# A change to a kernel

A Trainium2 kernel in raw Bass. Each change is traced through the code before it is run; then its result is given, and at the end why.

## The inputs

The reference program's inputs, by name, type and shape:

~~~text
L0_attn_x: float32 [16, 512, 128]
L0_attn_W_in: float32 [128, 512]
L0_attn_W_xp: float32 [256, 129]
L0_attn_W_B: float32 [64, 256]
L0_attn_W_C: float32 [64, 256]
L0_attn_W_out: float32 [256, 128]
L0_attn_D: float32 [256]
L0_attn_A_log: float32 []
L0_ffn_Wg: float32 [8, 128]
L0_ffn_ln_scale: float32 [8, 128]
L0_ffn_ln_bias: float32 [8, 128]
L0_ffn_W1: float32 [8, 128, 32]
L0_ffn_b1: float32 [8, 32]
L0_ffn_W2: float32 [8, 32, 128]
L0_ffn_b2: float32 [8, 128]
L1_attn_Wq: float32 [1024, 128]
L1_attn_Wk: float32 [1024, 128]
L1_attn_Wv: float32 [128, 128]
L1_attn_Wdl: float32 [192, 128]
L1_attn_Wdt: float32 [16, 128]
L1_attn_Wout: float32 [128, 128]
L1_attn_A_log: float32 [16]
L1_attn_dt_bias: float32 [16]
L1_attn_Lp: float32 [16, 12]
L1_attn_ln_g: float32 [128]
L1_attn_ln_b: float32 [128]
L1_ffn_wf: float32 [128, 128]
L1_ffn_uf: float32 [128, 128]
L1_ffn_bf: float32 [128]
L1_ffn_wi: float32 [128, 128]
L1_ffn_ui: float32 [128, 128]
L1_ffn_bi: float32 [128]
L1_ffn_wc: float32 [128, 128]
L1_ffn_uc: float32 [128, 128]
L1_ffn_bc: float32 [128]
L1_ffn_wo: float32 [128, 128]
L1_ffn_uo: float32 [128, 128]
L1_ffn_bo: float32 [128]
L1_ffn_in_c: float32 [128]
~~~

## The kernel

This version passes the check below. Parts that the changes do not touch are left out, as marked.

~~~python
import numpy as np
B, T, D = 16, 512, 128
TILES = T // 128
INNER, STATE = 256, 64
E, HID = 8, 32
H, HS, HD = 16, 64, 8
LEVELS = 10
CHUNK = 32
NODES = 32
EPS = 1e-5
BIG = 1e30
def _weight_columns():
# ... lines 13 to 27 left out
    for name, width in columns.items():
# ... lines 29 to 31 left out
def build(nc, x, weights, consts, out):
# ... lines 33 to 39 left out
    with ExitStack() as ctx:
# ... lines 41 to 49 left out
        def w(name, a=0, b=None, rows=128):
            at, width = wat[name]
            t = W if at < kept else gx
            at -= 0 if at < kept else kept
            return t[0:rows, at + a:at + (width if b is None else b)]
# ... lines 55 to 60 stand in the diff
        Mdelta = sb("Mdelta", 128)
        G = sb("G", H * 128)
        GT = sb("GT", H * 128)
# ... lines 64 to 67 left out
        b2_b = sb("b2_b", D, bf16, 32)
        ones = sb("ones", T, fp32, 16)
        xin = sb("xin", T)
# ... lines 71 to 73 left out
        xn = sb("xn", T)
        xh = sb("xh", T)
        xnT = sb("xnT", T)
        xhT = sb("xhT", T)
        sp0 = sb("sp0", T)
        decay0 = sb("decay0", T)
        xi = sb("xi", 2 * T)
        y = sb("y", 2 * T)
        th = sb("th", 2 * T)
        gelu = sb("gelu", 2 * T)
# ... lines 84 to 89 left out
        x1 = sb("x1", T)
# ... lines 91 to 94 left out
        mv2 = sb("mv2", TILES * 2)
        sm2 = sb("sm2", 2 * TILES)
# ... lines 97 to 109 left out
        gx = sb("gx", H * T)
# ... lines 111 to 122 left out
        lvs = sb("lvs", 128)
        cell = sb("cell", T)
        hx_dram = nc.dram_tensor("hx_scratch", (B, 128, T), fp32, kind="Internal").ap()
# ... lines 126 to 131 stand in the diff
            x_loaded st0_ready mv0_ready ln0_steps r0_ready vr_steps q0_ready rr_ready xn_ready xh_ready
            xnT_ps xhT_ps xnT_ready xhT_ready logit_ps top1_steps ohT_ready delta_ps sp0_steps delta_ready decay0_ready
            xi0_ps xi1_ps xi0_ready xi1_ready b0_ps b1_ps bx0_ready bx1_ready h0_ready h1_ready
            c0_ps c1_ps ch0_ready ch1_ready yd0_ready yd1_ready z0_ps z1_ps th0_ready th1_ready
            sz0_ready sz1_ready y0_ready y1_ready u0_ps u1_ps g0_ready g1_ready out0_ps x1_ready
            st1_ready mv1_ready ln1_ready r1_ready xn1_ready x1T_ps x1T_ready vdw_ps vdw_ready hx_stored
            lam_steps lam_ready dt_in dt_act dt_steps g_ready gT_ps cgC_ready cgT_ps cgt_ready cgc_ps
            lev_diff lev_neg e4_ready alpha_steps beta_ready vp_ready r_ps r_copied m_ps m_copied
            gx_ps gx_copied cgrow_ready diff_ready diff_min decay_ready nodes_ready nodesT_ready self_ready
# ... lines 141 to 152 stand in the diff
            return ap.broadcast_to(shape)
        def head_bank(h):
            return P1[(2 + h) % 5] if h < 4 else P1[(3, 4, 0)[(h - 4) % 3]]
        block = ctx.enter_context(nc.Block())
        def schedule(eng, stages, before, after):
            before()
            stages(None, 0)
            stages(0, 1)
            with eng.Fori(1, B - 1) as i:
                stages(i, i + 1)
            stages(B - 1, None)
            after()
        @block.sync
        def _(sp):
            def before():
                sp.dma_start(W[:, :], weights[:, 0:kept]).then_inc(R["loaded"], 16)
                sp.dma_start(gx[:, 0:wwidth - kept], weights[:, kept:wwidth]).then_inc(R["loaded"], 16)
                sp.dma_start(K[:, :], consts).then_inc(R["loaded"], 16)
            def load_x(j):
                if later(j):
                    sp.wait_ge(R["x1_ready"], j)
                src = x[j:j + 1] if isinstance(j, int) else x[bass.ds(j, 1)]
                sp.dma_start(view(xin[:, :], "p (a k d) -> p a k d", a=1, d=D),
                             view(src, "a (k p) d -> p a k d", p=128)).then_inc(R["x_loaded"], 16)
            def row(dram, b):
                return view(dram[b:b + 1] if isinstance(b, int) else dram[bass.ds(b, 1)], "a p n -> p (a n)")
            def store_hx(i):
                sp.wait_ge(R["vdw_ready"], 4 * i + 4)
                sp.dma_start(view(row(hx_dram, i), "p (k d) -> p k d", d=D),
                             view(vdw[:, :], "p (k c) -> p k c", k=TILES)[:, :, 304:432]).then_inc(R["hx_stored"], 16)
            def store_res(i):
                sp.wait_ge(R["res_ready"], i + 1)
                sp.dma_start(row(res_dram, i), res[:, :]).then_inc(R["res_stored"], 16)
            def stages(i, j):
                if j is not None:
                    load_x(j)
                if i is not None:
                    if later(i):
# ... lines 191 to 213 stand in the diff
            def before():
                pe.wait_ge(R["loaded"], 48)
                for n, half in enumerate(("B", "C")):
                    rows = slice(64 * n, 64 * n + 64)
                    for q in range(2):
                        mm = pe.matmul(P0[n][:, 256 * q:256 * q + 256],
                                       w("WxpT", 128 * q, 128 * q + 128)[rows, :], w("WBC")[rows, :],
                                       start=True, stop=True)
                mm.then_inc(R["setup_ps"], 1)
                for e in range(E):
                    mm = pe.matmul(P1[0][32 * (e % 4):32 * (e % 4) + 32, e // 4:e // 4 + 1],
                                   w("W1", HID * e, HID * e + HID), w("lnb", e, e + 1), start=True, stop=True)
                mm.then_inc(R["setup_ps"], 1)
                for q in range(2):
                    mm = pe.matmul(P1[1][:, 0:128], w("WinT", 128 * q, 128 * q + 128),
                                   spread(w("wdelta", q, q + 1), [128, 128]), start=(q == 0), stop=(q == 1))
                mm.then_inc(R["setup_ps"], 1)
                pe.wait_ge(R["setup_ev"], 2)
                for n in range(2):
                    for q in range(2):
                        mm = pe.matmul(P1[2][:, 256 * n:256 * n + 256], w("WinT", 128 * q, 128 * q + 128),
                                       tile(xi, n, 512)[:, 256 * q:256 * q + 256], start=(q == 0), stop=(q == 1))
                mm.then_inc(R["setup_ps"], 1)
                for g in range(4):
                    for n, (lhs, rhs) in enumerate(((WQ, WK), (WK, WQ))):
# ... lines 239 to 241 left out
                        for a in range(4):
                            h = 4 * g + a
                            rows, cols = slice(0, HS), slice(D * h, D * h + D)
                            mm = pe.matmul(bank[:, 128 * a:128 * a + 128], lhs[rows, cols], rhs[rows, cols],
                                           start=True, stop=True)
                        mm.then_inc(R["setup_ps"], 1)
                pe.wait_ge(R["setup_done"], 3)
            def turn_x(j):
                if not isinstance(j, int):
                    pe.wait_ge(R["tf_ready"], j - 1)
# ... lines 252 to 254 left out
                for n in range(TILES):
                    mm = pe.transpose(tile(P0[0], n), tile(xn, n), ident)
                mm.then_inc(R["xnT_ps"], 1)
# ... lines 258 to 262 left out
                for n in range(TILES):
                    mm = pe.transpose(tile(P0[1], n), tile(xh, n), ident)
                mm.then_inc(R["xhT_ps"], 1)
            def logits(j):
                if not isinstance(j, int):
                    pe.wait_ge(R["tg_ready"], j - 1)
                elif j == 1:
                    pe.wait_ge(R["x1_ready"], 1)
                pe.wait_ge(R["xnT_ready"], j + 1)
                pe.matmul(P0[2][0:32, :], w("WgT"), xnT[:, :], start=True, stop=True).then_inc(R["logit_ps"], 1)
                pe.matmul(P0[0][:, :], Mdelta[:, :], xnT[:, :], start=True, stop=True).then_inc(R["delta_ps"], 1)
            def project(j, bank, free, value, lhs, done):
                pe.wait_ge(R[free], value)
                pe.matmul(P0[bank][:, :], lhs, xnT[:, :], start=True, stop=True).then_inc(R[done], 1)
# ... lines 277 to 300 left out
            def out0(j):
# ... lines 302 to 304 left out
                for n in range(TILES):
# ... lines 306 to 310 left out
                    mm = pe.matmul(o, oh_b[0:24, t], b2_b[0:24, :], start=False, stop=True)
                mm.then_inc(R["out0_ps"], 1)
            def turn_x1(j):
                if later(j):
                    pe.wait_ge(R["lev_ready"], 4 * j)
                pe.wait_ge(R["xn1_ready"], j + 1)
                for n in range(TILES):
                    mm = pe.transpose(tile(P1[0], n), tile(xn1, n), ident)
                mm.then_inc(R["x1T_ps"], 1)
            def values(j):
                pe.wait_ge(R["x1T_ready"], j + 1)
                for n, free in enumerate(("dlam_ready", "ym_ready", "yt_ready", "x1T_ready")):
                    if n < 3 and later(j):
                        pe.wait_ge(R[free], 4 * j)
                    pe.matmul(P1[(2 + n) % 5][:, 0:VDW], tile(x1T, n), w("Wvdw"), start=True, stop=True)\
                        .then_inc(R["vdw_ps"], 1)
            def heads(i, a, b):
                for h in range(a, b):
                    if h < 4:
                        pe.wait_ge(R["vdw_ready"], 4 * i + h + 1)
                    else:
                        pe.wait_ge(R["gx_copied"], 16 * i + h - 2)
                    pe.matmul(head_bank(h)[:, :], tile(G, h), x1T[:, :], start=True, stop=True).then_inc(R["gx_ps"], 1)
            def gates_to_rows(i):
# ... lines 335 to 337 left out
                for n in range(TILES):
                    mm = pe.transpose(P1[1][0:16, 128 * n:128 * n + 128],
                                      dts[:, 576 + 16 * n:576 + 16 * n + 16], ident)
                mm.then_inc(R["gT_ps"], 1)
            def sums_to_tokens(i):
                pe.wait_ge(R["loaded"], 48)
                pe.wait_ge(R["cgC_ready"], i + 1)
                for n in range(TILES):
                    mm = pe.transpose(P1[2][:, 16 * n:16 * n + 16], cgC[:, 128 * n:128 * n + 128], k("ident", 0, 16, 16))
                mm.then_inc(R["cgT_ps"], 1)
# ... lines 348 to 370 left out
            def node_matrices(i):
                pe.wait_ge(R["r_copied"], 4 * i + 4)
                for g in range(4):
# ... lines 374 to 376 left out
                    for a in range(4):
                        h = 4 * g + a
                        mm = pe.matmul(bank[:, 120 * a:120 * a + 120], tile(GT, h),
                                       view(rs[:, 0:1920], "p (n c) -> p n c", c=128)[:, :, HD * h:HD * h + HD],
                                       start=True, stop=True)
                    mm.then_inc(R["m_ps"], 1)
            def pair_scores(i, n):
                if n == 0:
                    pe.wait_ge(R["cgC_ready"], i + 1)
                    pe.wait_ge(R["gx_copied"], 16 * i + 16)
                else:
                    pe.wait_ge(R["w_ready"], 4 * i + n)
                for c in range(4):
                    mm = pe.matmul(P1[1][32 * c:32 * c + 32, :], x1T[:, 128 * n + 32 * c:128 * n + 32 * c + 32],
                                   view(gx[:, :], "p (h t) -> p h t", h=H)[:, :, 128 * n + 32 * c:128 * n + 32 * c + 32],
                                   start=True, stop=True)
                mm.then_inc(R["s_ps"], 1)
# ... lines 394 to 402 left out
            def levels(i, n):
                pe.wait_ge(R["m_copied"], 4 * i + 4)
                if n > 0:
                    pe.wait_ge(R["lev_ready"], 4 * i + n)
                node = lambda a: tile(ms, a)
                bank = P1[0]
                for c in range(2):
                    pe.matmul(bank[64 * c:64 * c + 64, 0:128], x1T[:, 128 * n + 64 * c:128 * n + 64 * c + 64],
                              node(4 * n + c), start=True, stop=True)
                full = [4 * n + 2] + [[], [3], [7], [11, 7]][n]
                for a, m in enumerate(full):
                    mm = pe.matmul(bank[:, 128 * (a + 1):128 * (a + 2)], tile(x1T, n), node(m), start=True, stop=True)
                mm.then_inc(R["lev_ps"], 1)
            def chunk_values(i, n):
                if n > 0:
                    pe.wait_ge(R["ym_ready"], 4 * i + n)
                pe.wait_ge(R["m_copied"], 4 * i + 4)
                pe.wait_ge(R["w_ready"], 4 * i + n + 1)
                pe.wait_ge(R["vbd_ready"], 4 * i + n + 1)
                for g in range(4):
                    at = 512 * n + 128 * g
                    mm = pe.matmul(tile(P1[3], g), pair[:, at:at + 128], vbd[:, at:at + 128], start=True, stop=True)
                mm.then_inc(R["y1_ps"], 1)
            def chunk_sums(i, n):
# ... lines 427 to 429 left out
                for c in range(4):
                    mm = pe.matmul(P1[4][32 * c:32 * c + 32, 0:128], k("sum_heads"),
                                   view(tile(ym, n % 2, 512), "p (g c v) -> p g c v", g=4, c=4)[:, :, c, :],
                                   start=True, stop=True)
                mm.then_inc(R["y2_ps"], 1)
            def turn_out(i):
                pe.wait_ge(R["w_ready"], 4 * i + 4)
                pe.wait_ge(R["yt_ready"], 4 * i + 4)
                for n in range(TILES):
                    mm = pe.transpose(tile(P1[1], n), tile(yt, n), ident)
                mm.then_inc(R["ytT_ps"], 1)
            def project_out(i):
                pe.wait_ge(R["ytT_ready"], i + 1)
                for n in range(TILES):
                    mm = pe.matmul(tile(P1[1], n), tile(ytT, n), w("WoutT"), start=True, stop=True)
                mm.then_inc(R["wo_ps"], 1)
            def recurrence(i, j, n):
                if n == 0:
                    if later(i):
                        pe.wait_ge(R["c_ready"], i)
                free, done = ("g0_ready", "g1_ready", "x1_ready")[n], ("f_ps", "i_ps", "g_ps")[n]
                pe.wait_ge(R[free], B if j is None else j + 1)
                pe.matmul(P0[n][:, :], w("gates_x", 128 * n, 128 * n + 128), x1T[:, :], start=True, stop=False)
# ... lines 453 to 458 stand in the diff
                    turn_x(j)
                if i is not None:
                    gates_to_rows(i)
                    heads(i, 4, 6)
                    sums_to_tokens(i)
                    heads(i, 6, 8)
                    left_ends(i)
                if j is not None:
                    logits(j)
                if i is not None:
# ... lines 469 to 474 stand in the diff
                    scan_b(j)
                if i is not None:
                    heads(i, 14, H)
                if j is not None:
                    scan_c(j)
                if i is not None:
                    pair_scores(i, 0)
# ... lines 482 to 496 stand in the diff
                    pair_scores(i, 2)
                    pair_levels(i, 2)
                    chunk_values(i, 1)
                if j is not None:
                    gate_u(j, 0)
                if i is not None:
                    chunk_sums(i, 1)
                    levels(i, 2)
                if j is not None:
                    gate_u(j, 1)
                if i is not None:
# ... lines 508 to 537 stand in the diff
                act.preload_act_table_set("natural_log_exp_and_others")
            def gelus():
                act.preload_act_table_set("gelu_and_others")
            def before():
                logs()
# ... lines 543 to 546 left out
                for n in range(2):
                    cp = act.activation(tile(xi, n, 512), P0[n][:, :], ACT.Copy)
# ... lines 549 to 554 left out
                act.mul(w("uo"), w("uo"), 0.5).then_inc(R["setup_ev"], 1)
# ... lines 556 to 573 left out
            def turned(j):
                if later(j):
                    act.wait_ge(R["z1_ps"], j)
                act.wait_ge(R["xnT_ps"], j + 1)
                act.activation(xnT[:, :], P0[0][:, :], ACT.Copy).then_inc(R["xnT_ready"], 1)
                if later(j):
                    act.wait_ge(R["u1_ps"], j)
                act.wait_ge(R["xhT_ps"], j + 1)
                act.activation(xhT[:, :], P0[1][:, :], ACT.Copy).then_inc(R["xhT_ready"], 1)
            def delta(j):
# ... lines 584 to 586 left out
                act.activation(sp0[:, :], P0[0][:, :], ACT.Abs).then_inc(R["sp0_steps"], 1)
# ... lines 588 to 594 left out
            def xi_copy(j):
                if later(j):
                    act.wait_ge(R["yd1_ready"], j)
                for q, bank in ((0, 1), (1, 2)):
                    act.wait_ge(R[f"xi{q}_ps"], j + 1)
                    act.activation(tile(xi, q, T), P0[bank][:, :], ACT.Copy).then_inc(R[f"xi{q}_ready"], 1)
            def gates0(j):
                for q, bank in ((0, 1), (1, 2)):
# ... lines 603 to 605 left out
                    act.activation(tile(th, q, T), P0[bank][:, :], ACT.Tanh, scale=0.5).then_inc(R[f"th{q}_ready"], 1)
                if later(j):
                    act.wait_ge(R["out0_ps"], j)
                for q in range(2):
                    act.wait_ge(R[f"u{q}_ps"], j + 1)
                    act.activation(tile(gelu, q, T), P0[q][:, :], ACT.Gelu, bias=bias_u[:, q:q + 1])\
                        .then_inc(R[f"g{q}_ready"], 1)
            def rstd(i, mv, sm, ready, ln, done):
                act.wait_ge(R[ready], i + 1)
                act.activation(sm[:, 0:4], view(mv, "p (k s) -> p k s", s=2)[:, :, 1], ACT.Ln, bias=EPS)\
# ... lines 616 to 621 stand in the diff
                    act.wait_ge(R["lev_ps"], 4 * i)
                act.wait_ge(R["x1T_ps"], i + 1)
                act.activation(x1T[:, :], P1[0][:, :], ACT.Copy).then_inc(R["x1T_ready"], 1)
            def values(i, a, b):
                if a == 0 and later(i):
                    act.wait_ge(R["vbd_ready"], 4 * i)
                if a == 0 and later(i):
                    act.wait_ge(R["vp_ready"], i)
                if a == 0 and later(i):
                    act.wait_ge(R["hx_stored"], 16 * i)
                for n in range(a, b):
                    act.wait_ge(R["vdw_ps"], 4 * i + n + 1)
                    act.activation(tile(vdw, n, VDW), P1[(2 + n) % 5][:, 0:VDW], ACT.Copy)\
                        .then_inc(R["vdw_ready"], 1)
            def heads(i, a, b):
                for h in range(a, b):
                    if h == 0:
                        if later(i):
                            act.wait_ge(R["s_ps"], 4 * i)
                    act.wait_ge(R["gx_ps"], 16 * i + h + 1)
                    act.activation(tile(gx, h, T), head_bank(h)[:, :], ACT.Copy).then_inc(R["gx_copied"], 1)
# ... lines 643 to 691 left out
            def recurrence(i, n):
                ps, done = (("f_ps", "tf_ready"), ("i_ps", "ti_ready"), ("g_ps", "tg_ready"))[n]
# ... lines 694 to 709 stand in the diff
                    delta(j)
                if i is not None:
                    heads(i, 8, 10)
                    level_decay(i)
                    heads(i, 10, 12)
                if j is not None:
                    xi_copy(j)
                if i is not None:
                    heads(i, 12, 14)
                if j is not None:
                    decay(j)
                if i is not None:
                    heads(i, 14, H)
                    left_halves(i)
                    pair_decay(i)
                    node_matrices(i)
# ... lines 726 to 755 stand in the diff
            def before():
                dve.wait_ge(R["loaded"], 48)
# ... lines 758 to 765 left out
                for n in range(3):
# ... lines 767 to 769 left out
                    step(dve.scalar_tensor_tensor(am[:, 256:384], part, k("b2_part", n, n + 1, 32), am[:, 256:384],
                                                  ALU.mult, ALU.add))
# ... lines 772 to 803 left out
            def norm0(j):
                dve.wait_ge(R["x_loaded"], 16 * (j + 1))
                stats(xin, st0, mv0, "st0_ready", "mv0_ready", j)
# ... lines 807 to 813 left out
                normalise(xn, xin, mv0, r).then_inc(R["xn_ready"], 1)
                dve.wait_ge(R["q0_ready"], j + 1)
                dve.tensor_tensor(sm0[:, 24:28], sm0[:, 20:24], r, ALU.mult).then_inc(R["rr_ready"], 1)
                if later(j):
# ... lines 818 to 826 stand in the diff
                mx, mx2 = am[:, 512:528], am[:, 528:544]
                dve.wait_ge(R["top1_steps"], 7 * j + 1)
                dve.tensor_reduce(mx, lg, AX.X, ALU.max).then_inc(R["top1_steps"], 1)
                dve.wait_ge(R["top1_steps"], 7 * j + 2)
                dve.tensor_tensor(eq, lg, spread(mx.unsqueeze(2), [32, 16, E]), ALU.is_ge).then_inc(R["top1_steps"], 1)
                dve.wait_ge(R["top1_steps"], 7 * j + 3)
                dve.tensor_tensor(val, eq, spread(k("rank", rows=32).unsqueeze(1), [32, 16, E]), ALU.mult)\
                    .then_inc(R["top1_steps"], 1)
                dve.wait_ge(R["top1_steps"], 7 * j + 4)
                dve.tensor_reduce(mx2, val, AX.X, ALU.max).then_inc(R["top1_steps"], 1)
                dve.wait_ge(R["top1_steps"], 7 * j + 5)
                rows = view(oh[:, :], "p (c r e) -> p c r e", c=16, e=E)
                for r in range(3):
                    last = dve.tensor_tensor(rows[:, :, r], val, spread(mx2.unsqueeze(2), [32, 16, E]), ALU.is_equal)
                last.then_inc(R["top1_steps"], 1)
                dve.wait_ge(R["top1_steps"], 7 * j + 6)
                dve.transpose(ohT[:, :], oh[:, :]).then_inc(R["ohT_ready"], 1)
                dve.wait_ge(R["ohT_ready"], j + 1)
                if later(j):
                    dve.wait_ge(R["out0_ps"], j)
                dve.tensor_copy(oh_b[:, :], ohT[:, :])
                dve.tensor_scalar(mask_b[:, :], ohT[:, :], 1.0, BIG, ALU.subtract, ALU.mult)\
                    .then_inc(R["top1_steps"], 1)
# ... lines 850 to 855 left out
            def scan_inputs(j):
                if later(j):
                    dve.wait_ge(R["out0_ps"], j)
                for q, bank in ((0, 0), (1, 1)):
                    dve.wait_ge(R[f"b{q}_ps"], j + 1)
                    dve.wait_ge(R[f"xi{q}_ready"], j + 1)
                    dve.tensor_tensor(tile(y, q, T), P0[bank][:, :], tile(xi, q, T), ALU.mult)\
                        .then_inc(R[f"bx{q}_ready"], 1)
            def scans(j):
# ... lines 865 to 874 left out
                for q in range(2):
                    dve.wait_ge(R[f"ch{q}_ready"], j + 1)
                    dve.scalar_tensor_tensor(tile(y, q, T), tile(xi, q, T), w("Dskip", q, q + 1), tile(y, q, T),
                                             ALU.mult, ALU.add).then_inc(R[f"yd{q}_ready"], 1)
            def gate0(j, q):
                dve.wait_ge(R[f"th{q}_ready"], j + 1)
# ... lines 881 to 886 left out
            def sum0(j):
                dve.wait_ge(R["out0_ps"], j + 1)
                if later(j):
                    dve.wait_ge(R["res_init"], j)
                dve.tensor_tensor(x1[:, :], P0[2][:, :], xin[:, :], ALU.add).then_inc(R["x1_ready"], 1)
            def norm1(i):
                dve.wait_ge(R["x1_ready"], i + 1)
# ... lines 894 to 898 left out
                normalise(xn1, x1, mv1, sm1[:, 4:8]).then_inc(R["xn1_ready"], 1)
            def gates1(i):
                c = lambda n: dts[:, 64 * n:64 * n + 64]
                heads = lambda ap: view(ap, "p (k h) -> p k h", k=TILES)
                dve.wait_ge(R["vdw_ready"], 4 * i + 4)
                dve.tensor_tensor(heads(c(0)), view(vdw[:, :], "p (k c) -> p k c", k=TILES)[:, :, 288:304],
                                  spread(w("dtb").unsqueeze(1), [128, TILES, H]), ALU.add).then_inc(R["dt_in"], 1)
                dve.wait_ge(R["dt_act"], 3 * i + 2)
                dve.tensor_scalar(c(4), c(2), 1.0, 1.0, ALU.add, ALU.subtract).then_inc(R["dt_steps"], 1)
                dve.wait_ge(R["dt_act"], 3 * i + 3)
                dve.wait_ge(R["dt_steps"], 6 * i + 1)
                dve.scalar_tensor_tensor(c(5), c(4), 0.0, c(4), ALU.is_equal, ALU.add).then_inc(R["dt_steps"], 1)
# ... lines 911 to 918 left out
                dve.scalar_tensor_tensor(c(8), c(0), 0.0, c(7), ALU.max, ALU.add).then_inc(R["dt_steps"], 1)
# ... lines 920 to 922 left out
            def lam_sum(i):
                dve.wait_ge(R["lam_steps"], 3 * i + 3)
                l = view(lam[:, :], "p (k c) -> p k c", k=TILES)
                dve.scalar_tensor_tensor(l, view(vdw[:, :], "p (k c) -> p k c", k=TILES)[:, :, 128:288], 0.0, l,
                                         ALU.max, ALU.add).then_inc(R["lam_ready"], 1)
# ... lines 928 to 995 left out
            def pair_weights(i, n):
# ... lines 997 to 1001 left out
                dve.wait_ge(R["s_ps"], 4 * i + n + 1)
# ... lines 1003 to 1005 left out
            def level_sum(i, n):
# ... lines 1007 to 1014 left out
                last.then_inc(R["lev_ready"], 1)
                dve.wait_ge(R["lev_ready"], 4 * i + n + 1)
                count = sum(r[2] for r in runs)
                dve.tensor_reduce(lvs[:, :], view(lv[:, 0:128 * count], "p (l v) -> p v l", l=count), AX.X, ALU.add)\
                    .then_inc(R["levsum_ready"], 1)
            def own_heads(i, n):
                dve.wait_ge(R["y1_ps"], 4 * i + n + 1)
                if later(i, n // 2):
                    dve.wait_ge(R["y2_ps"], 4 * i + n - 1)
                dve.tensor_tensor(view(tile(ym, n % 2, 512), "p (m a e) -> p m a e", m=16, a=4),
                                  view(P1[3][:, :], "p (m a e) -> p m a e", m=16, a=4),
                                  spread(k("own_head").unsqueeze(1).unsqueeze(3), [128, 16, 4, HD]), ALU.mult)\
                    .then_inc(R["ym_ready"], 1)
            def tile_sum(i, n):
                dve.wait_ge(R["y2_ps"], 4 * i + n + 1)
                dve.wait_ge(R["levsum_ready"], 4 * i + n + 1)
                if n == 0:
# ... lines 1032 to 1042 stand in the diff
                normalise(ob, ob, mv2, sm2[:, 4:8]).then_inc(R["n_ready"], 1)
            def recurrence(i):
                dve.wait_ge(R["tf_ready"], i + 1)
                if later(i):
                    dve.wait_ge(R["c_ready"], i)
                dve.scalar_tensor_tensor(tf[:, :], tf[:, :], 1.0, cell[:, :], ALU.add, ALU.mult).then_inc(R["fc_ready"], 1)
                dve.wait_ge(R["tg_ready"], i + 1)
                dve.wait_ge(R["ti_ready"], i + 1)
                dve.scalar_tensor_tensor(ti[:, :], ti[:, :], 1.0, tg[:, :], ALU.add, ALU.mult).then_inc(R["ig_ready"], 1)
                dve.wait_ge(R["fc_ready"], i + 1)
# ... lines 1053 to 1063 stand in the diff
                    token_sums(i)
                    level_factors(i)
# ... lines 1066 to 1076 stand in the diff
                    scans(j)
                if i is not None:
                    pair_weights(i, 0)
                    level_sum(i, 0)
                    pair_weights(i, 1)
                    own_heads(i, 0)
                if j is not None:
                    gate0(j, 0)
                if i is not None:
# ... lines 1086 to 1125 stand in the diff
            def residual(j):
                pool.wait_ge(R["x1_ready"], j + 1)
                if later(j):
                    pool.wait_ge(R["res_stored"], 16 * j)
                pool.tensor_tensor(view(res[:, :], "p (k d) -> p k d", d=D), view(x1[:, :], "p (k d) -> p k d", d=D),
                                   spread(w("lnbias").unsqueeze(1), [128, TILES, D]), ALU.add).then_inc(R["res_init"], 1)
            def own_values(i):
# ... lines 1133 to 1135 left out
                for n in range(TILES):
                    v = view(vdw[:, VDW * n:VDW * n + 128], "p (g v) -> p g v", g=4)
                    pool.tensor_tensor(view(tile(vbd, n, 512), "p (g c v) -> p g c v", g=4, c=4),
                                       spread(v.unsqueeze(2), [128, 4, 4, 32]),
                                       spread(k("own_chunk").unsqueeze(1).unsqueeze(3), [128, 4, 4, 32]), ALU.mult)\
                        .then_inc(R["vbd_ready"], 1)
            def own_level(i):
# ... lines 1143 to 1145 left out
                pool.tensor_tensor(view(self_lam[:, :], "p (m t) -> p m t", t=CHUNK),
                                   spread(view(lam[:, :], "p (m l) -> p m l", l=LEVELS)[:, :, 0:1], [128, 64, CHUNK]),
                                   spread(k("diag").unsqueeze(1), [128, 64, CHUNK]), ALU.mult).then_inc(R["self_ready"], 1)
            def level_values(i):
# ... lines 1150 to 1152 left out
                for n, runs in enumerate((((0, 5),), ((0, 3), (4, 1)), ((0, 4),), ((0, 3),))):
                    v = view(vdw[:, VDW * n:VDW * n + 128], "p (h e) -> p h e", e=HD)
                    bt = view(beta[:, 80 * n:80 * n + 80], "p (s h) -> p s h", h=H)
                    for slot, count in runs:
                        last = pool.tensor_tensor(view(vp[:, at:at + 128 * count], "p (s h e) -> p s h e", s=count, e=HD),
                                                  spread(v.unsqueeze(1), [128, count, H, HD]),
                                                  spread(bt[:, slot:slot + count].unsqueeze(3), [128, count, H, HD]),
# ... lines 1160 to 1167 left out
            def finish(i):
                pool.wait_ge(R["n_ready"], i + 1)
                pool.tensor_tensor(view(ob[:, :], "p (k d) -> p k d", d=D), view(ob[:, :], "p (k d) -> p k d", d=D),
# ... lines 1171 to 1188 stand in the diff
def _pack(columns, parts):
    at, width = _offsets(columns)
    out = np.zeros((128, width), np.float32)
# ... lines 1192 to 1278 left out
~~~

## The check

Each version is built for the chip and then run in the instruction-level simulator with its race detector on. The run must end, and the outputs must be finite and agree with the reference within bounds. A version can fail by a data race, a semaphore race, a deadlock, NaN or inf, wrong values, a read of memory that it has not written, or a refusal by the build. The simulator fills memory that was never written with NaN and refuses most reads of bytes that still belong to an earlier tile.

## Change 1, to the kernel above

~~~diff
--- before.py
+++ after.py
@@ -55,6 +55,8 @@
         def k(name, a=0, b=None, rows=128):
             at, width = cat[name]
             return K[0:rows, at + a:at + (width if b is None else b)]
+        def tile(t, n, width=128):
+            return t[:, n * width:(n + 1) * width]
         ident = k("ident")
         MB = sb("MB", INNER)
         MC = sb("MC", INNER)
@@ -126,6 +128,11 @@
         res_dram = nc.dram_tensor("res_scratch", (B, 128, T), fp32, kind="Internal").ap()
         res = sb("res", T)
         WQ, WK = w("Wq"), w("Wk")
+        FIRST = B // 2
+        end_hx = [tile(t, n, T) for t in (y, gelu, th, xi) for n in range(2)] + [tile(gx, n, T) for n in range(FIRST)]
+        end_res = [xnT[:, :], xhT[:, :], xn[:, :], xh[:, :], xin[:, :]] + [tile(G, n, T) for n in range(3)] \
+            + [tile(gx, n, T) for n in range(FIRST, B - 1)] + [res[:, :]]
+        c_out = x1
         P0 = [psum(f"p0_{n}") for n in range(3)]
         P1 = [psum(f"p1_{n}") for n in range(5)]
         names = """loaded folded setup_ps setup_ev setup_done
@@ -141,12 +148,10 @@
             s_ps lam_ps dlam_ready w_ready vbd_ready y1_ps ym_ready y2_ps lev_ps lev_ready levsum_ready
             yt_ready ytT_ps ytT_ready wo_ps ob_ready st2_ready mv2_ready ln2_ready r2_ready n_ready
             res_init skip_ready ng_ready res_ready res_stored f_ps i_ps g_ps tf_ready ti_ready tg_ready fc_ready ig_ready c_ready
-            cp_ps cp_ready fin_loaded0 fin_loaded1 fin_sum fin_tanh fin_add fin_stored""".split()
+            cp_ps cp_ready end_loaded0 end_loaded1 end_sum end_tanh end_add end_stored""".split()
         R = {n: sem(n) for n in names}
         def later(i, n=0):
             return not (isinstance(i, int) and i == 0 and n == 0)
-        def tile(t, n, width=128):
-            return t[:, n * width:(n + 1) * width]
         def view(ap, spec, **sizes):
             return ap.rearrange(spec, **sizes)
         def spread(ap, shape):
@@ -191,23 +196,32 @@
                         store_res(i - 1)
                     store_hx(i)
             def after():
-                store_res(B - 1)
-                sp.wait_ge(R["res_stored"], 16 * B)
+                def load(b):
+                    half = R[f"end_loaded{b // FIRST}"]
+                    sp.dma_start(end_hx[b], row(hx_dram, b)).then_inc(half, 16)
+                    if b < B - 1:
+                        sp.dma_start(end_res[b], row(res_dram, b)).then_inc(half, 16)
+                def store(b):
+                    sp.wait_ge(R["end_add"], b + 1)
+                    sp.dma_start(view(out[b], "(k p) d -> p k d", p=128),
+                                 view(end_hx[b], "p (k d) -> p k d", d=D)).then_inc(R["end_stored"], 16)
+                sp.wait_ge(R["res_stored"], 16 * (B - 1))
                 sp.wait_ge(R["hx_stored"], 16 * B)
-                sp.wait_ge(R["out0_ps"], B)
-                def load(b, buf):
-                    sp.dma_start(tile(y, buf, T), row(res_dram, b)).then_inc(R[f"fin_loaded{buf}"], 16)
-                    sp.dma_start(tile(gelu, buf, T), row(hx_dram, b)).then_inc(R[f"fin_loaded{buf}"], 16)
-                load(0, 0)
-                load(1, 1)
-                for b in range(B):
-                    sp.wait_ge(R["fin_add"], b + 1)
-                    sp.dma_start(view(out[b], "(k p) d -> p k d", p=128),
-                                 view(tile(y, b % 2, T), "p (k d) -> p k d", d=D)).then_inc(R["fin_stored"], 16)
-                    if b + 2 < B:
-                        sp.wait_ge(R["fin_stored"], 16 * (b + 1))
-                        load(b + 2, b % 2)
-                sp.wait_ge(R["fin_stored"], 16 * B)
+                sp.wait_ge(R["x1_ready"], B)
+                sp.wait_ge(R["u1_ps"], B)
+                for b in range(5):
+                    load(b)
+                sp.wait_ge(R["gx_ps"], 16 * B)
+                for b in range(5, FIRST):
+                    load(b)
+                for b in range(FIRST):
+                    store(b)
+                sp.wait_ge(R["s_ps"], 4 * B)
+                for b in range(FIRST, B):
+                    load(b)
+                for b in range(FIRST, B):
+                    store(b)
+                sp.wait_ge(R["end_stored"], 16 * B)
             schedule(sp, stages, before, after)
         @block.tensor
         def _(pe):
@@ -453,6 +467,9 @@
                 pe.matmul(P0[n][:, :], w("gates_c", 128 * n, 128 * n + 128), cell[:, :],
                           start=False, stop=True).then_inc(R[done], 1)
             def stages(i, j):
+                if j is None:
+                    for n in range(3):
+                        recurrence(i, j, n)
                 if i is not None:
                     heads(i, 0, 4)
                 if j is not None:
@@ -469,6 +486,8 @@
                     heads(i, 8, 12)
                 if j is not None:
                     scan_x(j)
+                else:
+                    cell_out()
                 if i is not None:
                     heads(i, 12, 14)
                 if j is not None:
@@ -482,15 +501,15 @@
                     left_halves(i)
                     pair_levels(i, 0)
                     node_matrices(i)
+                    pair_scores(i, 1)
                     levels(i, 0)
-                    pair_scores(i, 1)
                     pair_levels(i, 1)
                     chunk_values(i, 0)
                 if j is not None:
                     gate_z(j, 0)
                 if i is not None:
+                    levels(i, 1)
                     chunk_sums(i, 0)
-                    levels(i, 1)
                 if j is not None:
                     gate_z(j, 1)
                 if i is not None:
@@ -508,30 +527,31 @@
                     pair_scores(i, 3)
                     pair_levels(i, 3)
                     chunk_values(i, 2)
+                    levels(i, 3)
                     chunk_sums(i, 2)
-                    levels(i, 3)
+                    chunk_values(i, 3)
                 if j is not None:
                     out0(j)
-                if i is not None:
-                    chunk_values(i, 3)
-                    recurrence(i, j, 0)
-                    recurrence(i, j, 1)
-                    recurrence(i, j, 2)
+                    if i is not None:
+                        recurrence(i, j, 0)
+                        recurrence(i, j, 1)
+                    turn_x1(j)
+                if i is not None:
                     chunk_sums(i, 3)
-                if j is not None:
-                    turn_x1(j)
-                if i is not None:
+                    if j is not None:
+                        recurrence(i, j, 2)
                     turn_out(i)
+                if j is not None:
+                    values(j)
+                if i is not None:
                     project_out(i)
-                if j is not None:
-                    values(j)
-            def after():
+            def cell_out():
                 pe.wait_ge(R["c_ready"], B)
-                pe.wait_ge(R["lev_ready"], 4 * B)
-                for n in range(TILES):
-                    mm = pe.matmul(tile(P1[0], n), tile(cell, n), w("uo"), start=True, stop=True)
+                pe.wait_ge(R["tf_ready"], B)
+                for n in range(TILES):
+                    mm = pe.matmul(tile(P0[0], n), tile(cell, n), w("uo"), start=True, stop=True)
                 mm.then_inc(R["cp_ps"], 1)
-            schedule(pe, stages, before, after)
+            schedule(pe, stages, before, lambda: None)
         @block.scalar
         def _(act):
             def logs():
@@ -616,6 +636,8 @@
                     .then_inc(R[ln], 1)
                 act.wait_ge(R[ln], i + 1)
                 act.activation(sm[:, 4:8], sm[:, 0:4], ACT.Exp, scale=-0.5).then_inc(R[done], 1)
+            def rstd2(i):
+                rstd(i, mv2[:, :], sm2, "mv2_ready", "ln2_ready", "r2_ready")
             def turned1(i):
                 if later(i):
                     act.wait_ge(R["g_ps"], i)
@@ -694,16 +716,27 @@
                 act.wait_ge(R[ps], i + 1)
                 act.activation((tf, ti, tg)[n][:, :], P0[n][:, :], ACT.Tanh, bias=w("gate_b", n, n + 1),
                                scale=(0.5, 0.5, 1.0)[n]).then_inc(R[done], 1)
+            def end_tanh(b):
+                act.wait_ge(R["end_sum"], b + 1)
+                act.activation(end_hx[b], end_hx[b], ACT.Tanh).then_inc(R["end_tanh"], 1)
             def stages(i, j):
                 if j is not None:
                     rstd0(j)
                 if i is not None:
+                    heads(i, 0, 2)
                     gate_logs(i)
-                    heads(i, 0, 2)
+                    heads(i, 2, 4)
+                if j is not None:
+                    turned(j)
+                if i is not None:
+                    if later(i):
+                        rstd2(i - 1)
                     lam_logs(i)
-                    heads(i, 2, 4)
-                if j is not None:
-                    turned(j)
+                if j is None:
+                    gelus()
+                    for n in range(3):
+                        recurrence(i, n)
+                    logs()
                 if i is not None:
                     heads(i, 4, 8)
                 if j is not None:
@@ -726,30 +759,30 @@
                 gelus()
                 if j is not None:
                     gates0(j)
+                else:
+                    for b in range(FIRST):
+                        end_tanh(b)
                 logs()
                 if j is not None:
                     rstd(j, mv1[:, :], sm1, "mv1_ready", "ln1_ready", "r1_ready")
-                if i is not None:
-                    gelus()
-                    recurrence(i, 0)
-                    recurrence(i, 1)
-                if j is not None:
+                    if i is not None:
+                        gelus()
+                        recurrence(i, 0)
+                        recurrence(i, 1)
                     turned1(j)
                 if i is not None:
-                    recurrence(i, 2)
                     project_out(i)
+                    if j is not None:
+                        recurrence(i, 2)
                 if j is not None:
                     values(j, 0, 1)
-                logs()
-                if j is not None:
+                    logs()
                     values(j, 1, TILES)
-                if i is not None:
-                    rstd(i, mv2[:, :], sm2, "mv2_ready", "ln2_ready", "r2_ready")
             def after():
+                rstd2(B - 1)
                 gelus()
-                for b in range(B):
-                    act.wait_ge(R["fin_sum"], b + 1)
-                    act.activation(tile(gelu, b % 2, T), tile(gelu, b % 2, T), ACT.Tanh).then_inc(R["fin_tanh"], 1)
+                for b in range(FIRST, B):
+                    end_tanh(b)
             schedule(act, stages, before, after)
         @block.vector
         def _(dve):
@@ -818,9 +851,10 @@
                     dve.wait_ge(R["xhT_ps"], j)
                 dve.wait_ge(R["rr_ready"], j + 1)
                 normalise(xh, xin, mv0, sm0[:, 24:28]).then_inc(R["xh_ready"], 1)
-            def top1(j):
+            def turn_logits(j):
                 dve.wait_ge(R["logit_ps"], j + 1)
                 dve.transpose(lgT[:, :], P0[2][0:32, :]).then_inc(R["top1_steps"], 1)
+            def top1(j):
                 lg = view(lgT[:, :], "p (c e) -> p c e", e=32)[:, :, 0:E]
                 eq = view(am[:, 0:128], "p (c e) -> p c e", e=E)
                 val = view(am[:, 128:256], "p (c e) -> p c e", e=E)
@@ -1032,11 +1066,12 @@
                     if later(i):
                         dve.wait_ge(R["ytT_ps"], i)
                 dve.tensor_tensor(tile(yt, n), lvs[:, :], P1[4][:, 0:128], ALU.add).then_inc(R["yt_ready"], 1)
-            def norm2(i):
+            def attention_out(i):
                 dve.wait_ge(R["wo_ps"], i + 1)
                 if later(i):
                     dve.wait_ge(R["ng_ready"], i)
                 dve.tensor_tensor(ob[:, :], P1[1][:, :], skip[:, :], ALU.add).then_inc(R["ob_ready"], 1)
+            def norm2(i):
                 dve.wait_ge(R["ob_ready"], i + 1)
                 stats(ob, st2, mv2, "st2_ready", "mv2_ready", i)
                 dve.wait_ge(R["r2_ready"], i + 1)
@@ -1053,11 +1088,25 @@
                 dve.wait_ge(R["ig_ready"], i + 1)
                 dve.wait_ge(R["g_ps"], i + 1)
                 dve.scalar_tensor_tensor(cell[:, :], tf[:, :], 0.5, ti[:, :], ALU.mult, ALU.add).then_inc(R["c_ready"], 1)
+            def cell_out():
+                dve.wait_ge(R["cp_ps"], 1)
+                dve.wait_ge(R["res_init"], B)
+                dve.tensor_tensor(view(c_out[:, :], "p (k d) -> p k d", d=D), view(P0[0][:, :], "p (k d) -> p k d", d=D),
+                                  spread(w("bo").unsqueeze(1), [128, TILES, D]), ALU.add).then_inc(R["cp_ready"], 1)
+            def end_add(b):
+                dve.wait_ge(R["end_tanh"], b + 1)
+                if b == B - 1:
+                    dve.wait_ge(R["res_ready"], B)
+                dve.tensor_tensor(end_hx[b], end_hx[b], end_res[b], ALU.add).then_inc(R["end_add"], 1)
             def stages(i, j):
                 if j is not None:
                     norm0(j)
                 if i is not None:
                     gates1(i)
+                    if later(i):
+                        if j is not None:
+                            recurrence(i - 1)
+                        norm2(i - 1)
                     lam_sum(i)
                     sums(i)
                     node_lams(i)
@@ -1066,11 +1115,16 @@
                     node_rows(i)
                 if j is not None:
                     delta(j)
+                    turn_logits(j)
                 if i is not None:
                     level_weights(i)
                 if j is not None:
                     top1(j)
                     scan_inputs(j)
+                else:
+                    recurrence(i - 1)
+                    recurrence(i)
+                    cell_out()
                 if i is not None:
                     pair_exponents(i)
                 if j is not None:
@@ -1086,40 +1140,34 @@
                     tile_sum(i, 0)
                     level_sum(i, 1)
                     pair_weights(i, 2)
+                    own_heads(i, 1)
                 if j is not None:
                     gate0(j, 1)
                 if i is not None:
-                    own_heads(i, 1)
                     tile_sum(i, 1)
                     level_sum(i, 2)
                     pair_weights(i, 3)
                     own_heads(i, 2)
                     tile_sum(i, 2)
                     level_sum(i, 3)
-                if j is not None:
+                if j is None:
+                    for b in range(FIRST):
+                        end_add(b)
+                else:
                     sum0(j)
                     norm1(j)
                 if i is not None:
                     own_heads(i, 3)
                     tile_sum(i, 3)
-                    recurrence(i)
-                    norm2(i)
+                    attention_out(i)
             def after():
-                dve.wait_ge(R["cp_ps"], 1)
-                dve.tensor_tensor(view(xi[:, 0:T], "p (k d) -> p k d", d=D), view(P1[0][:, :], "p (k d) -> p k d", d=D),
-                                  spread(w("bo").unsqueeze(1), [128, TILES, D]), ALU.add).then_inc(R["cp_ready"], 1)
-                dve.wait_ge(R["cp_ready"], 1)
-                def add_tanh(b):
-                    dve.wait_ge(R["fin_tanh"], b + 1)
-                    t = tile(y, b % 2, T)
-                    dve.tensor_tensor(t, t, tile(gelu, b % 2, T), ALU.add).then_inc(R["fin_add"], 1)
-                for b in range(B):
-                    dve.wait_ge(R[f"fin_loaded{b % 2}"], 32 * (b // 2 + 1))
-                    t = tile(gelu, b % 2, T)
-                    dve.tensor_tensor(t, t, xi[:, 0:T], ALU.add).then_inc(R["fin_sum"], 1)
-                    if b >= 1:
-                        add_tanh(b - 1)
-                add_tanh(B - 1)
+                norm2(B - 1)
+                dve.wait_ge(R["end_loaded1"], 16 * (2 * (B - FIRST) - 1))
+                for b in range(FIRST, B):
+                    dve.tensor_tensor(end_hx[b], end_hx[b], c_out[:, :], ALU.add).then_inc(R["end_sum"], 1)
+                    if b > FIRST:
+                        end_add(b - 1)
+                end_add(B - 1)
             schedule(dve, stages, before, after)
         @block.gpsimd
         def _(pool):
@@ -1171,18 +1219,24 @@
                                    spread(w("lng").unsqueeze(1), [128, TILES, D]), ALU.mult).then_inc(R["ng_ready"], 1)
                 pool.wait_ge(R["ng_ready"], i + 1)
                 pool.tensor_tensor(res[:, :], res[:, :], ob[:, :], ALU.add).then_inc(R["res_ready"], 1)
+            def end_sum(b):
+                pool.tensor_tensor(end_hx[b], end_hx[b], c_out[:, :], ALU.add).then_inc(R["end_sum"], 1)
             def stages(i, j):
                 if i is None:
-                    residual(j)
                     return
                 own_values(i)
+                if later(i):
+                    finish(i - 1)
                 own_level(i)
                 keep_skip(i)
+                residual(i)
                 level_values(i)
-                finish(i)
-                if j is not None:
-                    residual(j)
-            schedule(pool, stages, lambda: None, lambda: None)
+                if j is None:
+                    pool.wait_ge(R["cp_ready"], 1)
+                    pool.wait_ge(R["end_loaded0"], 16 * 2 * FIRST)
+                    for b in range(FIRST):
+                        end_sum(b)
+            schedule(pool, stages, lambda: None, lambda: finish(B - 1))
 def _columns_of(a, rows=128):
     n = a.shape[0] // rows
     return a.reshape(n, rows, -1).transpose(1, 0, 2).reshape(rows, -1)
~~~

### Trace

1. The diff in order.
- `tile` moves earlier. `end_hx`, `end_res`, `c_out = x1` alias y, gelu, th, xi, gx, xnT, xhT, xn, xh, xin, G, res. The `fin_*` semaphores become `end_*`.
- Sync `after`: loads all 16 batches into those aliases, gated by `res_stored`, `hx_stored`, `x1_ready`, `u1_ps`, `gx_ps`, `s_ps`.
- Tensor: three `recurrence(i, j, n)` head the last stage; `cell_out` uses P0[0]; `pair_scores`, `levels`, `chunk_*`, `turn_x1`, `values` are reordered.
- Scalar: `heads(i, 0, 2)` now precedes `gate_logs(i)`; `rstd2(i - 1)` moves into the next stage; last-stage recurrence tanhs and `end_tanh` are added.
- Vector: `turn_logits` and `attention_out` are split off; `recurrence(i - 1)` and `norm2(i - 1)` move into stage i; the last stage has recurrence, `cell_out`, `end_add`.
- GpSimd: `finish(i - 1)` and `residual(i)` move; `end_sum` is added.

2. New tiles. `end_hx` has 8 halves of 2*T buffers plus gx tiles 0..7, so 16. `end_res` has 5 + 3 + gx tiles 8..14 + res, so 16. G holds 2048 columns and three tiles use 1536. No two entries overlap. There is no new SBUF allocation.

3. Load counts. `load(b)` for b = 0..7 issues 16 DMAs on `end_loaded0`, total 256; GpSimd waits `16 * 2 * FIRST` = 256. For b = 8..15 there are 8 + 7 = 15 DMAs, total 240; Vector waits `16 * (2 * (B - FIRST) - 1)` = 240. Both waits are for the full total, so the Trainium skill's warning (DMA page) about intermediate values of a shared DMA semaphore does not bite.

4. Are the load destinations free? `x1_ready` 16 comes from `sum0(15)`, which waited `out0_ps` 16, so the y and gelu reads are over, and xin is read by that same add. `u1_ps` 16 is the wait that Scalar uses before rewriting xhT. G tiles wait on `gx_ps` 256, whose matmuls read G. gx waits on `s_ps` 64, the same guard that `heads` uses with `4 * i`. These hold as far as the printed lines go.

5. Residual handling. `residual(i)` takes `res_init` to i+1, and `sum0(i+1)` waits `res_init` >= i+1. `residual(i)` waits `res_stored` >= 16*i, supplied by `store_res(i - 1)` in Sync's stage i after `finish(i - 1)`. The order closes. `c_out` aliases x1 and is written after `res_init` 16.

6. First trip with both indices, stages(0, 1). Tensor runs `recurrence(0, 1, 0)` with no `c_ready` wait; `turn_x1(1)` waits `lev_ready` 4, supplied by `level_sum(0, 3)` ahead of `sum0(1)`. Scalar's `turned1(1)` waits `g_ps` 1, from `recurrence(0, 1, 2)` after `chunk_sums(0, 3)`. Does that last one depend on `turned1(1)`? It needs `own_heads(0, 3)`, which follows `norm1(1)`; that needs `r1_ready`, issued before `turned1`. No circle there. Vector does no recurrence in this stage, so `c_ready` stays 0.

7. Middle trip, stages(7, 8). Vector: `norm0(8)`, `gates1(7)`, then `recurrence(6)` takes `c_ready` to 7. Later Tensor's `recurrence(7, 8, 0)` waits `c_ready` >= 7: met. Do Scalar's moved `heads(7, 0, 2)` starve `gates1`? They need `gx_ps` 113 and 114, from Tensor's `heads(7, 0, 4)`, which open its stage here, needing only `vdw_ready` from stage 6 (values(7, ...)). Then `gate_logs(7)` runs and `gates1` proceeds. `rstd2(6)` follows `turned(8)`, whose transposes need `norm0(8)`, already done; `norm2(6)` then gets `r2_ready`. No cycle appears in the steady state.

8. Stage (14, 15). Vector runs `recurrence(13)`, so `c_ready` = 14. Tensor's `recurrence(14, 15, 0)` waits `c_ready` >= 14: met. Scalar produces tf, ti, tg for 14. Vector does not run `recurrence(14)` in this stage.

9. Last stage, i = 15, j None. Tensor opens with
`if j is None: for n in range(3): recurrence(i, j, n)`.
For n = 0, `later(15)` is true, so `pe.wait_ge(R["c_ready"], i)` asks for `c_ready` >= 15. The other wait, `R[free]` with value B, is not the issue. Who supplies 15? The only increment printed is the last line of Vector's `recurrence`, and call k brings the value to k+1, so `recurrence(14)` must run.

10. Where is Vector's `recurrence(14)`? In the early place it is guarded: `if later(i): if j is not None: recurrence(i - 1)`. With j None it is skipped. It stands in the later `else: recurrence(i - 1); recurrence(i); cell_out()`, behind `gates1(15)`, `norm2(14)`, `lam_sum(15)`, `sums(15)` and `level_weights(15)`. Can Vector get there while Tensor stands still?

11. `gates1(15)` contains `dve.wait_ge(R["dt_act"], 3 * i + 2)`, i.e. 47. These are the softplus steps that Scalar computes for the gates in `gate_logs(15)`; its body is left out, but `dt_act` is produced per batch from `dt_in`, which `gates1(15)` itself increments just before. Scalar's last stage starts with `heads(i, 0, 2)`, and h = 0 waits `act.wait_ge(R["gx_ps"], 16 * i + h + 1)` = 241. `gx_ps` is incremented only by Tensor's `heads`; after batch 14 it is 240. Tensor's `heads(15, 0, 4)` stands after its three recurrences.

12. The cycle: Tensor `recurrence(15, None, 0)` waits for Vector `recurrence(14)`; Vector is held in `gates1(15)` by `dt_act`; Scalar is held in `heads(15, 0)` by `gx_ps` 241; Tensor cannot issue `heads(15, 0)`. Each engine handles its own stream in order. The only pull-ahead the Trainium skill states is LDWEIGHTS over matmuls in flight (TensorE page), which cannot carry later matmuls past a semaphore wait.

13. Does the result rest on the hidden `gate_logs` body? A second circle exists. Before the else branch Vector must also finish `norm2(14)`, which waits `r2_ready` 15. Scalar supplies that in `rstd2(i - 1)`, printed after `heads(15, 0, 2)` and `heads(15, 2, 4)`. That path is wholly printed: `gx_ps` 241 blocks Scalar, `r2_ready` stays 14, and Vector never passes `norm2(14)`.

14. Remaining places. Sync's `after` wait on `gx_ps` 256 and GpSimd's wait on `cp_ready` would merely stand behind this. Tensor's `cell_out` waits `tf_ready` 16 before reusing P0[0], which is sound. `end_add(15)` waits `res_ready` 16 before reading res, also sound.

15. Weighing: aliases, counts and the steady loop close on the printed lines. The last stage has a circular wait among Tensor, Vector and Scalar that does not depend on timing. No earlier race was found. The forecast is a hang on entering the last stage, with `c_ready` stuck at 14.

Verdict before the run: it deadlocks (chance of passing: 3 in 100).

### Result

The version deadlocked.

~~~text
DeadlockException: Deadlock detected!
simulate(): machine quiescent with 17 timeline(s) still parked — deadlock:
  core 0 I-1626: parked on SemWait { wait: SyncWait { sync_type: semaphore, id: 187, ant_name: Some("gx_ps"), wait_mode: sem_ge_imm, wait_value: Some(241), wait_reg: None }, receive_overhead_ns: 8 }
  core 0 I-2459: parked on SemWait { wait: SyncWait { sync_type: semaphore, id: 169, ant_name: Some("dt_act"), wait_mode: sem_ge_imm, wait_value: Some(47), wait_reg: None }, receive_overhead_ns: 7 }
  core 0 I-2743: parked on SemWait { wait: SyncWait { sync_type: semaphore, id: 216, ant_name: Some("n_ready"), wait_mode: sem_ge_imm, wait_value: Some(15), wait_reg: None }, receive_overhead_ns: 35 }
[cut]
~~~

## Trying a fix

Steps 9 to 13 found this. The `gx_ps` 241 wait is Scalar's `heads(15, 0, 2)`, the `dt_act` 47 wait Vector's `gates1(15)`, the `n_ready` 15 wait GpSimd's `finish(14)`; Tensor's line is cut. Vector must run `recurrence(14)` before `gates1(15)`, and only once.

~~~diff
--- before.py
+++ after.py
@@ -1102,4 +1102,6 @@
                 if j is not None:
                     norm0(j)
+                else:
+                    recurrence(i - 1)
                 if i is not None:
                     gates1(i)
@@ -1123,5 +1125,4 @@
                     scan_inputs(j)
                 else:
-                    recurrence(i - 1)
                     recurrence(i)
                     cell_out()
~~~

`recurrence(14)` needs only tanhs and matmuls of stage (14, 15), so `c_ready` reaches 15 and releases Tensor, whose heads release Scalar and `gates1(15)`. `recurrence(15)` still makes the total 16. The early `c_ready` 15 also orders the reuse of P0, tf, ti and tg. The risk is a later fault: the new `cell_out` waits and the aliased load buffers have never run, and some of their readers stand in left-out lines. Chance of passing: 75 in 100.

The patched version passed the check.

The run confirms that the circle is gone, that the `cell_out` waits are met and that the check finds no second fault behind it; the patched version was not run on a chip. The patch cures the fault. It gives up only that `gates1(15)` could be issued ahead of the batch 14 cell update. "Vector must run `recurrence(14)` before `gates1(15)`" holds only while Tensor opens with `recurrence(15, None, 0)`.

## Why change 1 failed

The deciding rule comes from the code: each queue is in order, so a wait that opens Tensor's stage needs a producer ahead of every Vector wait that depends on Tensor's later work. Before the change, Vector ran `recurrence(i)` within stage i, so the next stage's cell matmuls found their count reached. A chip would hang too (not run): the Trainium skill's "Debugging Trainium Hangs" lists unsatisfiable waits as a cause.

The trace in hindsight. The forecast of a hang was right, and steps 9 to 12 decided it. Step 11 leaned on the left-out body of `gate_logs` for `dt_act`; the message confirms where Vector is parked, though not which call raises the semaphore. Step 13 gave an independent printed path through `norm2(14)`; Vector stopped earlier, in `gates1(15)`, so that path was not reached, and the patched version does not have that circle either, because Tensor is released first. The patched version also bears out the aliases and load counts of steps 2 to 5, for the simulator only.

To carry over. When a producer call is moved across iterations of a software-pipelined kernel, walk the peeled last stage on every engine: check that the deferred call comes before any wait that depends on the consumer which now opens that stage.
